# A change to a kernel

A Trainium2 kernel in raw Bass. Each change is traced through the code before it is run; then its result is given, and at the end why.

## The inputs

From the reference program:

~~~python
kernel_name = 'mk_early_fusion_d1_tok_img768_r4_c4f79b'
~~~

The reference program's inputs, by name, type and shape:

~~~text
x: float32 [4, 3, 96, 96]
txt: float32 [4, 512, 192]
L0_tok_curve: int32 [256, 2]
L0_tok_proj_w: float32 [192, 3]
L0_tok_proj_b: float32 [192]
L0_attn_Wq: float32 [192, 768]
L0_attn_Wk: float32 [192, 768]
L0_attn_Wv: float32 [192, 384]
L0_attn_Wg: float32 [192, 384]
L0_attn_Wo: float32 [384, 192]
L0_attn_gn_weight: float32 [384]
L0_attn_gn_bias: float32 [384]
L0_ffn_P: float32 [8, 192, 16]
L0_ffn_C: float32 [8, 64, 16]
L0_ffn_W1: float32 [8, 64, 16, 32]
L0_ffn_b1: float32 [8, 64, 32]
L0_ffn_W2: float32 [8, 64, 32, 16]
L0_ffn_b2: float32 [8, 64, 16]
L0_ffn_G1: float32 [128, 64]
L0_ffn_g1b: float32 [64]
L0_ffn_G2: float32 [64, 192]
L0_ffn_g2b: float32 [192]
~~~

## The kernel

This version passes the check below. Parts that the changes do not touch are left out, as marked.

~~~python
from contextlib import ExitStack
import concourse.bass as bass
from concourse import mybir
F32 = mybir.dt.float32
BF16 = mybir.dt.bfloat16
I32 = mybir.dt.int32
ALU = mybir.AluOpType
ACT = mybir.ActivationFunctionType
AXX = mybir.AxisListType.X
P = 128
B, CIN, IMG = 4, 3, 96
NPATCH, TXT, D = 256, 512, 192
D2 = D - P
T = NPATCH + TXT
CH = T // P
TILES = B * CH
PAIRS = TILES // 2
H, DQK, DV = 6, 128, 64
QK = H * DQK
HV = H * DV
VP = HV // P
S, R, M, TOPK, HID, GH = 8, 16, 64, 4, 32, 64
# ... lines 23 to 29 left out
JBANK, PBANK, TBANK, WBANK, YBANK = 2, 3, 4, 5, 7
TAKEN = -2.0 ** 100
# ... lines 32 to 35 left out
def fused_layer(nc, t):
# ... lines 37 to 42 left out
    with ExitStack() as ctx:
        def alloc(stack, name, shape, dt=F32):
            return stack.enter_context(nc.sbuf_tensor(name, shape, dt))
        def sb(name, shape, dt=F32):
            return alloc(ctx, name, shape, dt)
        def sem(name):
            return ctx.enter_context(nc.semaphore(name))
        h = sb("h", [P, TILES, D])
        ident = sb("ident", [P, P])
# ... lines 52 to 59 left out
        zT = sb("zT", [P, B * T])
# ... lines 61 to 65 left out
        gmv = sb("gmv", [P, B, VP, 2])
        gm = sb("gm", [P, 2, VP, 2])
        gtmp = sb("gtmp", [P, 6, 2, VP])
        gscale = sb("gscale", [P, B, VP])
        gbias = sb("gbias", [P, B, VP])
# ... lines 71 to 74 left out
        HALF = TILES // 2
# ... lines 76 to 103 left out
        with ExitStack() as region:
# ... lines 105 to 108 left out
            curve_bc = alloc(region, "curve_bc", [IMG, NPATCH, 2], I32)
# ... lines 110 to 112 left out
            iota_x = alloc(region, "iota_x", [P, IMG])
            row_hot = alloc(region, "row_hot", [IMG, NPATCH])
            col_hot = alloc(region, "col_hot", [P, 2, IMG])
            pix = alloc(region, "pix", [P, 2, B * CIN + 1])
            pixT = alloc(region, "pixT", [B * CIN + 1, 2, P])
            wblk = alloc(region, "wblk", [B * CIN + 1, B * D])
        gap_b = ctx.enter_context(nc.sbuf_tensor("region_b", [P, 2 * HALF * VP * P], F32))
        with ExitStack() as region:
            wcat = alloc(region, "wcat", [P, 2, 2 * QK + 2 * HV])
            rope = alloc(region, "rope", [P, CH, 4, P])
# ... lines 123 to 137 stand in the diff
            ring = alloc(region, "ring", [P, RING, BLK])
            wbc = alloc(region, "wbc", [P, 4, 2, BLK])
            wT_odd = alloc(region, "wT_odd", [P, 4, BLK])
            w2cur = alloc(region, "w2cur", [P, 8, 4, 32])
            b2w = alloc(region, "b2w", [P, S, 32])
            sel = alloc(region, "sel", [P, 2, P], BF16)
# ... lines 144 to 147 left out
        ps = ctx.enter_context(nc.psum_tensor("ps", [P, 8 * 512], F32))
        def bank(n, a=0, b=512, p0=0, p1=P):
            return ps[p0:p1, n * 512 + a:n * 512 + b]
        block = ctx.enter_context(nc.Block())
        names = ("zeroed ld_img ld_text ld_row ld_col ld_wblk ld_q ld_k ld_vg ld_rope0 ld_rope1 ld_small ld_osc fill_set ld_mid ld_late ld_sel ld_w1 ld_scr0 ld_scr1 st_w1 st_z hot seen picked_s pix_t pixt_s img image "
                 "st1 st2 ln_var ln_std ln_done xn_d xn_t xn_e "
                 "q_full k_full v_full g_full rq rk aq ak v_out g_out turned kept sc m st_full st_out at_full o_out dchain "
# ... lines 155 to 163 left out
        def sums_before(k):
            return 2 * (k - k // CH)
        def attention_over(eng):
            eng.wait_ge(s["o_out"], TILES)
            eng.wait_ge(s["g_out"], TILES)
            eng.wait_ge(s["st_out"], sums_before(PAIRS))
        def gates_of(tile):
            blk, col = divmod(tile, 4)
            return (wT_odd if blk % 2 else wT_even)[:, :, col * P:col * P + P]
        def z_parts_of(blk):
            return zp[:, :, :]
        def outs(a, b, step=1):
            half = a // HALF
            return (oT_a, oT_b)[half][:, a - half * HALF:b - half * HALF:step, :, :]
        def gated(a, b):
            half = a // HALF
            return (gate_a, gate_b)[half][:, a - half * HALF:b - half * HALF, :, :]
# ... lines 181 to 184 left out
        def _(sp):
            sp.dma_start(xim.rearrange("p (n x) -> p n x", x=IMG),
                         t["x"].rearrange("b c y x -> y (b c) x")).then_inc(s["ld_img"], 16)
            sp.dma_start(curve_bc[:, :, :], _bcast(t["curve"], IMG)).then_inc(s["ld_row"], 16)
# ... lines 189 to 191 left out
            sp.dma_start(ident[:, :], t["ident"]).then_inc(s["ld_wblk"], 16)
            sp.dma_start(wblk[:, :], t["wblk"]).then_inc(s["ld_wblk"], 16)
            def load_wcat(what, a, b):
                sp.dma_start(wcat[:, 0, a:b], t["wcat"][0:P, a:b]).then_inc(s[what], 16)
                for x in range(2):
                    sp.dma_start(wcat[D2 * x:D2 * x + D2, 1, a:b], t["wcat"][P:D, a:b]).then_inc(s[what], 16)
            for b in range(B):
# ... lines 199 to 202 left out
            sp.dma_start(rope[:, 0:2, :, :], t["rope"][:, 0:2, :, :]).then_inc(s["ld_rope0"], 16)
# ... lines 204 to 209 left out
            sp.dma_start(rope[:, 2:CH, :, :], t["rope"][:, 2:CH, :, :]).then_inc(s["ld_rope1"], 16)
            for dst, src in ((gnw[:, :], t["gnw"]), (gnb[:, :], t["gnb"]),
# ... lines 212 to 214 left out
                sp.dma_start(dst, src).then_inc(s["ld_mid"], 16)
            sp.dma_start(w1f[:, :], t["w1"]).then_inc(s["ld_w1"], 16)
            sp.dma_start(b1f[:, :], t["b1"]).then_inc(s["ld_w1"], 16)
            sp.dma_start(w_parts[:, :, :, :, :, 3, :].rearrange("a j t r m n -> (a j t r m) n").bitcast(F32),
                         t["zeros"].to_broadcast([S * M // 2, B * T // 2])).then_inc(s["zeroed"], 16)
# ... lines 220 to 227 left out
            def store_rows(tile):
                sp.wait_ge(s["wT_done"], tile + 1)
                blk, col = divmod(tile, 4)
# ... lines 231 to 257 left out
            def load_w2(i, half):
                if i > 0:
                    sp.wait_ge(s["second_done"], 8 * (i - 1) + 4 * half + 4)
                sp.dma_start(w2cur[:, 4 * half:4 * half + 4, :, :].rearrange("p q j r -> p (q j r)"),
                             t["w2"][i % 4, :, 512 * half:512 * half + 512]).then_inc(s["w2_hi" if half else "w2_lo"], 16)
# ... lines 263 to 288 left out
            for dst, src in ((b2w[:, :, :], t["b2"]), (g1[:, :, :], t["g1"]), (g1b[:, 0:1], t["g1b"]), (g2[:, :], t["g2"])):
                sp.dma_start(dst, src).then_inc(s["ld_late"], 16)
# ... lines 291 to 332 left out
        def _(pe):
            def keep_warm(n, to):
                for _ in range(n):
                    pe.matmul(bank(to), vn[:, 0, 0:2, :].rearrange("p e v -> p (e v)"),
                              vn[:, :, :, :].rearrange("p a e v -> p (a e v)")[:, 0:512], start=True, stop=True)
# ... lines 338 to 341 left out
            for n in range(2):
                for k in range(3):
                    mm = pe.matmul(bank(3 * n + k, 0, 384), row_hot[:, n * P:n * P + P],
                                   xim[:, 384 * k:384 * k + 384], start=True, stop=True)
                mm.then_inc(s["seen"], 1)
            def turn_pix(n):
                pe.wait_ge(s["picked_s"], n + 1)
                pe.transpose(bank(6 + n, 0, P, 0, B * CIN + 1), pix[:, n, :], ident[:, :]).then_inc(s["pix_t"], 1)
# ... lines 350 to 362 left out
            def xn_turn(k):
                pe.wait_ge(s["xn_d"], k + 1)
                for n in range(3):
                    mm = pe.transpose(bank(7, n * P, n * P + P), xn[:, n, :], ident[:, :])
                mm.then_inc(s["xn_t"], 1)
            def whole(to, k, x, col, n):
                for a in range(0, n, 512):
                    w = min(512, n - a)
                    pe.matmul(bank(to + a // 512, 0, w), xnT[:, k % 2, x, :], wcat[:, 0, col + a:col + a + w],
                              start=True, stop=False)
            def rest(to, step, k, col, n):
                for a in range(0, n, 512):
                    w = min(512, n - a)
                    for x in range(2):
                        mm = pe.matmul(bank(to + step * x + a // 512, 0, w), xnT[D2 * x:D2 * x + D2, k % 2, 2, :],
                                       wcat[D2 * x:D2 * x + D2, 1, col + a:col + a + w], start=False, stop=True)
                return mm
            def queries(k, x):
# ... lines 381 to 387 stand in the diff
                for x in range(2):
                    pe.wait_ge(s["rq"], 2 * k + x + 1)
                    whole(2 * x, k, x, QK, QK)
                rest(0, 2, k, QK, QK).then_inc(s["k_full"], 1)
            def values(k):
                if k == 0:
                    pe.wait_ge(s["ld_vg"], 16 * 3)
                pe.wait_ge(s["rk"], 2 * k + 1)
                for x in range(2):
                    whole(x, k, x, 2 * QK, HV)
                rest(0, 1, k, 2 * QK, HV).then_inc(s["v_full"], 1)
            def gates(k):
                pe.wait_ge(s["rk"], 2 * k + 2)
                for x in range(2):
                    for g in range(VP):
                        col = 2 * QK + HV + g * P
                        pe.matmul(bank(2 + x, g * P, g * P + P), wcat[:, 0, col:col + P], xnT[:, k % 2, x, :],
                                  start=(g == 0), stop=False, skip_group_check=True)
                for g in range(VP):
                    col = 2 * QK + HV + g * P
                    for x in range(2):
                        mm = pe.matmul(bank(2 + x, g * P, g * P + P), wcat[D2 * x:D2 * x + D2, 1, col:col + P],
                                       xnT[D2 * x:D2 * x + D2, k % 2, 2, :], start=False, stop=True,
# ... lines 411 to 440 stand in the diff
                if k % CH:
                    pe.wait_ge(s["st_out"], sums_before(k))
                for g in range(VP):
                    for part in range(2 if k % CH else 1):
                        for e in range(2):
                            o = bank(4 + x, g * P, g * P + P, e * DV, e * DV + DV)
                            if part == 0:
# ... lines 448 to 454 stand in the diff
                pe.wait_ge(s["ld_small"], 16 * 3)
                pe.wait_ge(s["gn_in"], bb + 1)
                pe.matmul(bank(to, 0, 12), halves[:, :], gmv[:, 2 * bb:2 * bb + 2, :, :].rearrange("p b g k -> p (b g k)"),
                          start=True, stop=True).then_inc(s["gn_m"], 1)
            def gn_spread(bb, to):
                pe.wait_ge(s["gn_dev"], bb + 1)
                pe.matmul(bank(to, 0, 6), halves[:, :], gtmp[:, 1, :, :].rearrange("p b g -> p (b g)"),
                          start=True, stop=True).then_inc(s["gn_v"], 1)
            def wo_pair(k, to):
# ... lines 464 to 468 left out
                for x in range(2):
                    for g in range(VP):
                        mm = pe.matmul(bank(to, x * D, x * D + D), v[:, x, g, :], wo[:, g, :], start=(g == 0),
                                       stop=(g == VP - 1))
                mm.then_inc(s["wo_s"], 1)
            def turn_x2(k, to):
                pe.wait_ge(s["x2_d"], k + 1)
                for x in range(2):
                    n = 2 * (k % 2) + x
                    pe.transpose(bank(to, x * P, x * P + P), x2[:, n, 0:P], ident[:, :])
                    mm = pe.transpose(bank(to, 256 + x * P, 256 + x * P + P, 0, D2), x2[:, n, P:D], ident[:, :])
                mm.then_inc(s["x2_t"], 1)
            def project_z(blk, to):
                pe.wait_ge(s["x2_e"], 2 * blk + 2)
                pe.matmul(bank(to), pw[:, 0, :], x2T[:, 0, :], start=True, stop=False)
                pe.matmul(bank(to), pw[0:D2, 1, :], x2T[0:D2, 1, :], start=False, stop=True).then_inc(s["z_s"], 1)
            def scores(tile, to):
                mm = pe.matmul(bank(to), zT[:, tile * P:tile * P + P], cblk[:, :], start=True, stop=True)
                mm.then_inc(s["s_full"], 1)
            def turn_gates(tile, to):
                pe.wait_ge(s["p_w"], LENT + tile + 1)
                for g in range(4):
                    mm = pe.transpose(bank(to, g * P, g * P + P),
                                      wn[:, 2 * g:2 * g + 2, :].rearrange("p s m -> p (s m)"), ident[:, :])
                mm.then_inc(s["t_full"], 1)
# ... lines 494 to 496 left out
            for k in range(PAIRS):
                p = k - 1
                last = p >= 0
                if last:
                    turn(p, 0)
                if k == 11:
                    pe.wait_ge(s["res"], 5)
                    turn_gates(1, 7)
                queries(k, 0)
# ... lines 506 to 512 stand in the diff
                    turn_x2(0, 7)
                if k == 10:
                    pe.wait_ge(s["res"], 3)
                    scores(1, 7)
                if k == 11:
# ... lines 518 to 539 left out
                if last:
                    if p % CH < CH - 1:
# ... lines 542 to 573 left out
            pe.wait_ge(s["v_out"], TILES)
# ... lines 575 to 581 left out
            pe.wait_ge(s["g_out"], TILES)
# ... lines 583 to 614 left out
            def first(g, j):
                i, n, blk, a, kt = place(g)
                to = (0, 1, JBANK, TBANK)[j]
                col = kt * (32 * HID) + n * P
# ... lines 619 to 639 left out
            def duo_gates(g):
# ... lines 641 to 647 left out
                for j in range(2):
                    q = 32 * ((n // 2 + j) % 4)
                    mm = pe.matmul(bank(WBANK + j), sel[q:q + 32, n % 2, :], wst[q:q + 32, i % 2, j, :],
                                   start=True, stop=True)
                mm.then_inc(s["duo_w"], 1)
            def second(g):
# ... lines 654 to 669 left out
                for j in range(4):
                    mm = pe.matmul(bank(YBANK, 0, 512, 32 * j, 32 * j + 32), w2cur[:, n, j, :],
                                   ring[:, (4 * g + j) % RING, :],
                                   start=False, stop=(n == 7 and kt == 1), skip_group_check=True)
                mm.then_inc(s["second_done"], 1)
            def first_final(blk, to):
                pe.wait_ge(s["y_kept"], 2 * blk + 2)
                for a in range(2):
                    mm = pe.matmul(bank(to, 0, 512, 0, GH), g1[:, a, :], ysum[:, 2 * blk + a, :],
                                   start=(a == 0), stop=(a == 1))
                mm.then_inc(s["u_full"], 1)
            def second_final(blk, half, to):
                pe.wait_ge(s["u_done"], blk + 1)
                if 2 * blk + half > 0:
                    pe.wait_ge(s["fin_h"], 2 * blk + half)
                for n in range(2):
                    col = (2 * half + n) * P
                    mm = pe.matmul(bank(to, n * D, n * D + D), uT[:, col:col + P], g2[:, :], start=True, stop=True)
                mm.then_inc(s["o_full"], 1)
# ... lines 689 to 740 left out
        def _(act):
            act.wait_ge(s["fill_set"], 1)
            act.activation(act_carrier[:, :], act_carrier[:, :], ACT.Sqrt)
            def pix_out(n):
                act.wait_ge(s["pix_t"], n + 1)
                act.copy(pixT[:, n, :], bank(6 + n, 0, P, 0, B * CIN + 1)).then_inc(s["pixt_s"], 1)
            def image_out(m, n, k):
                act.wait_ge(s["img"], m)
                act.copy(h[:, 12 * k + 2 * n:12 * k + 2 * n + 2, :],
# ... lines 750 to 759 left out
            def xn_out(k):
                act.wait_ge(s["xn_t"], k + 1)
                if k > 1:
                    act.wait_ge(s["g_full"], k - 1)
                act.copy(xnT[:, k % 2, :, :], bank(7, 0, 3 * P).rearrange("p (x n) -> p x n", x=3)).then_inc(s["xn_e"], 1)
            def keep(k, x):
# ... lines 766 to 772 stand in the diff
            def load_w1(a):
                lo = 4 * a
                for n, k in enumerate((0, 1, 0, 2, 0, 1)):
                    act.dma_start(w1st[R * n:R * n + R, lo:lo + 4, :],
                                  w1_parts[k, 4 * a * R:4 * a * R + 4 * R, :]
                                  .rearrange("(s r) n -> r s n", r=R)).then_inc(s["ld_scr1" if a else "ld_scr0"], 16)
# ... lines 779 to 782 left out
            def normed(bb, half):
                act.wait_ge(s["gn_done"], bb + 1)
                for x in range(2):
                    b = 2 * bb + x
                    first = 12 * bb + 6 * half + x
                    for g in range(VP):
                        v = outs(first, first + 5, 2)[:, :, g, :]
                        mm = act.activation(v, v, ACT.Identity, bias=gbias[:, b, g:g + 1], scale=gscale[:, b, g:g + 1])
                mm.then_inc(s["yn"], 1)
            def x2_make(k, n):
# ... lines 793 to 795 left out
                for x in range(2):
                    tile = 2 * k + x
                    mm = act.activation(x2[:, 2 * (k % 2) + x, :], h[:, tile, :], ACT.Identity,
                                        bias=shift[:, tile:tile + 1], scale=rstd[:, tile:tile + 1])
                mm.then_inc(s["x2_d"], 1)
            def x2_out(k, at):
# ... lines 802 to 804 left out
                col = (k % 2) * 2 * P
                act.copy(x2T[:, 0, col:col + 2 * P], bank(at, 0, 2 * P))
                act.copy(x2T[0:D2, 1, col:col + 2 * P], bank(at, 2 * P, 4 * P, 0, D2)).then_inc(s["x2_e"], 1)
            def z_out(blk, at):
                act.wait_ge(s["z_s"], blk + 1)
                act.copy(zT[:, blk * BLK:blk * BLK + BLK], bank(at)).then_inc(s["z_e"], 1)
            def z_high(blk):
# ... lines 812 to 814 left out
                act.copy(z_parts_of(blk)[:, 0, :], zT[:, blk * BLK:blk * BLK + BLK]).then_inc(s["z_hi"], 1)
            def z_mid(blk):
                act.wait_ge(s["z_r"], blk + 1)
                act.copy(z_parts_of(blk)[:, 1, :], zr[:, :]).then_inc(s["z_mid"], 1)
            def copy_scores(tile, at):
# ... lines 820 to 822 left out
                act.copy(sc[:, :, 0:M], bank(at).rearrange("p (s m) -> p s m", m=M)).then_inc(s["s_copied"], 1)
# ... lines 824 to 826 left out
            def keep_gates(tile, at):
# ... lines 828 to 831 left out
                act.copy(gates_of(tile), bank(at).rearrange("p (g n) -> p g n", g=4)).then_inc(s["wT_done"], 1)
# ... lines 833 to 835 left out
            act.activation(act_carrier[:, :], ident[:, 0:1], ACT.Silu)
            for k in range(PAIRS):
# ... lines 838 to 847 left out
                if k == 1:
                    act.wait_ge(s["ld_w1"], 32)
                    act.copy(w1p[:, 0, :], w1f[:, :])
                    act.copy(b1p[:, 0, :], b1f[:, :]).then_inc(s["b_hi"], 1)
                if k == 3:
                    act.wait_ge(s["b_r"], 1)
                    act.copy(w1p[:, 1, :], w1f[:, :])
                    act.copy(b1p[:, 1, :], b1f[:, :]).then_inc(s["b_mid"], 1)
# ... lines 856 to 879 left out
                for x in range(2):
                    act.wait_ge(s["g_full"], k + 1)
                    act.activation(gated(2 * k + x, 2 * k + x + 1).rearrange("p o g n -> p (o g n)"), bank(2 + x, 0, 384),
                                   ACT.Silu).then_inc(s["g_out"], 1)
# ... lines 884 to 915 left out
            def keep_y(m):
                act.wait_ge(s["second_done"], 16 * m + 16)
                act.copy(ysum[:, m, :], bank(YBANK)).then_inc(s["y_kept"], 1)
# ... lines 919 to 962 left out
        def _(dve):
            links = [0]
            def link(ins):
                links[0] += 1
                ins.then_inc(s["dchain"], 1)
# ... lines 968 to 970 left out
            dve.tensor_scalar(row_hot[:, :], curve_bc[:, :, 1], iota_p[0:IMG, 0:1], None, ALU.is_equal).then_inc(s["hot"], 1)
            dve.wait_ge(s["ld_col"], 16 * 2)
            link(dve.tensor_copy(curve_f[:, :, :], curve_n[:, :, :]))
            for n in range(2):
                ins = dve.tensor_scalar(col_hot[:, n, :], iota_x[:, :], curve_f[:, n, 0:1], None, ALU.is_equal)
            link(ins)
            for n in range(2):
                dve.wait_ge(s["seen"], n + 1)
                link(dve.tensor_tensor(picked.rearrange("p (k b x) -> p k b x", k=3, x=IMG),
                                       ps[:, 3 * n * 512:(3 * n + 3) * 512].rearrange("p (k f) -> p k f", k=3)[:, :, 0:384]
                                       .rearrange("p k (b x) -> p k b x", x=IMG),
                                       _mid2(col_hot[:, n, :], 3, 4), ALU.mult))
                dve.tensor_reduce(pix[:, n, 0:B * CIN], picked.rearrange("p (n x) -> p n x", x=IMG), AXX,
                                  ALU.add).then_inc(s["picked_s"], 1)
# ... lines 985 to 993 left out
            def variances(a, b):
                st = stats[:, a:b, :]
                l0, l1, l2 = lns[:, 0, a:b], lns[:, 1, a:b], lns[:, 2, a:b]
                link(dve.tensor_tensor(l0, st[:, :, 1], st[:, :, 4], ALU.add))
                link(dve.tensor_scalar(mean[:, a:b], l0, 0.5, None, ALU.mult))
                link(dve.tensor_tensor(l1, st[:, :, 1], st[:, :, 4], ALU.subtract))
                link(dve.tensor_tensor(l0, l1, l1, ALU.mult))
                link(dve.tensor_tensor(l1, st[:, :, 2], st[:, :, 5], ALU.add))
                link(dve.tensor_scalar(l1, l1, 1.0 / D, EPS, ALU.mult, ALU.add))
                dve.scalar_tensor_tensor(l2, l0, 0.25, l1, ALU.mult, ALU.add).then_inc(s["ln_var"], 1)
# ... lines 1004 to 1006 left out
            def shifts(n, a, b):
                inverses(n, a, b)
                dve.scalar_tensor_tensor(shift[:, a:b], mean[:, a:b], -1.0, rstd[:, a:b], ALU.mult,
                                         ALU.mult).then_inc(s["ln_done"], 1)
# ... lines 1011 to 1013 left out
            def xn_make(k):
                if k > 0:
                    dve.wait_ge(s["xn_t"], k)
                for x in range(2):
                    n = 2 * k + x
                    dve.tensor_scalar(xn[:, x, :], h[:, n, 0:P], mean[:, n:n + 1], rstd[:, n:n + 1],
                                      ALU.subtract, ALU.mult)
                    ins = dve.tensor_scalar(xn[:, 2, D2 * x:D2 * x + D2], h[:, n, P:D], mean[:, n:n + 1],
                                            rstd[:, n:n + 1], ALU.subtract, ALU.mult)
                ins.then_inc(s["xn_d"], 1)
            xn_make(0)
            dve.wait_ge(s["image"], 4)
            tile_stats(texts[6:])
            tile_stats(range(12, 16))
            dve.wait_ge(s["st1"], TILES)
# ... lines 1029 to 1052 stand in the diff
                    dve.wait_ge(s["ld_small"], 16 * 3)
                else:
                    dve.wait_ge(s["at_full"], 2 * (k - 1) + x + 1)
                    dve.wait_ge(s["st_full"], sums_before(k - 1) + (x + 1) * ((k - 1) % CH < CH - 1))
                dve.tensor_tensor(vn[:, x, :, :], bank(x, 0, HV).rearrange("p (h v) -> p h v", v=DV),
                                  _last(vscale[:, k % CH, :], DV), ALU.mult).then_inc(s["v_out"], 1)
            def add_sums(k, x):
                dve.wait_ge(s["st_full"], sums_before(k) + x + 1)
                if k > 0:
                    dve.wait_ge(s["at_full"], 2 * (k - 1) + x + 1)
                new = state[:, (k + 1) % 2, x, :, :].rearrange("p h v -> p (h v)")
                old = state[:, k % 2, x, :, :].rearrange("p h v -> p (h v)")
                two, four = bank(4 + x, 384, 512), bank(6, x * 256, x * 256 + 256)
                if k % CH == 0:
                    dve.tensor_copy(new[:, 0:2 * DV], two)
                    dve.tensor_copy(new[:, 2 * DV:], four).then_inc(s["st_out"], 1)
                else:
                    dve.wait_ge(s["st_out"], sums_before(k))
                    dve.tensor_tensor(new[:, 0:2 * DV], two, old[:, 0:2 * DV], ALU.add)
                    dve.tensor_tensor(new[:, 2 * DV:], four, old[:, 2 * DV:], ALU.add).then_inc(s["st_out"], 1)
            def mask(k, x):
                dve.wait_ge(s["sc"], 2 * k + 2)
                if k > 0:
                    dve.wait_ge(s["at_full"], 2 * (k - 1) + x + 1)
                col = 4 * 512 + x * QK
                dve.tensor_tensor(pT[:, x, :, :], ps[:, col:col + QK].rearrange("p (h n) -> p h n", n=P),
                                  _mid(causal[:, :], H), ALU.mult).then_inc(s["m"], 1)
            def outputs(k, x):
                dve.wait_ge(s["at_full"], 2 * k + x + 1)
                if k == 0:
                    dve.wait_ge(s["ld_osc"], 16)
                dve.tensor_tensor(outs(2 * k + x, 2 * k + x + 1).rearrange("p o g n -> p (o g n)"), bank(4 + x, 0, HV),
                                  oscale[:, k % CH, :, :].rearrange("p g n -> p (g n)"), ALU.mult).then_inc(s["o_out"], 1)
            def group_stats(k):
                dve.wait_ge(s["o_out"], 2 * k + 2)
                for x in range(2):
                    for g in range(VP):
                        ins = dve.bn_stats(gns[:, 2 * k + x, g, :], outs(2 * k + x, 2 * k + x + 1)[:, 0, g, :])
                ins.then_inc(s["st1"], 1)
            def gn_aggr(bb):
                dve.wait_ge(s["st1"], TILES + 6 * bb + 6)
                for x in range(2):
                    first = 12 * bb + x
                    for g in range(VP):
                        ins = dve.bn_aggr(gmv[:, 2 * bb + x, g, :], gns[:, first:first + 11:2, g, :])
                ins.then_inc(s["gn_in"], 1)
            def gn_dev(bb, at):
                dve.wait_ge(s["gn_m"], bb + 1)
                mv = gmv[:, 2 * bb:2 * bb + 2, :, :]
                link(dve.tensor_copy(gm[:, :, :, :], bank(at, 0, 12).rearrange("p (b g k) -> p b g k", b=2, g=VP)))
                link(dve.tensor_tensor(gtmp[:, 0, :, :], mv[:, :, :, 0], gm[:, :, :, 0], ALU.subtract))
                dve.tensor_tensor(gtmp[:, 1, :, :], gtmp[:, 0, :, :], gtmp[:, 0, :, :], ALU.mult).then_inc(s["gn_dev"], 1)
                link(dve.tensor_scalar(gtmp[:, 4, :, :], gm[:, :, :, 1], EPS, None, ALU.add))
            def gn_var(bb, at):
                dve.wait_ge(s["gn_v"], bb + 1)
                dve.tensor_tensor(gtmp[:, 2, :, :], bank(at, 0, 6).rearrange("p (b g) -> p b g", b=2), gtmp[:, 4, :, :],
                                  ALU.add).then_inc(s["gn_var"], 1)
            def gn_scale(bb):
# ... lines 1111 to 1114 left out
                link(dve.tensor_tensor(sc_, gtmp[:, 0, :, :], _mid(gnw[:, :], 2), ALU.mult))
                link(dve.tensor_tensor(gtmp[:, 5, :, :], gm[:, :, :, 0], sc_, ALU.mult))
                dve.tensor_tensor(bi, _mid(gnb[:, :], 2), gtmp[:, 5, :, :], ALU.subtract).then_inc(s["gn_done"], 1)
            def gate_mul(k):
# ... lines 1119 to 1123 left out
                dve.tensor_tensor(v, v, gated(2 * k, 2 * k + 2).rearrange("p a g n -> p (a g n)"),
                                  ALU.mult).then_inc(s["yg_e"], 1)
            def normed(half):
                bb = 1
                dve.wait_ge(s["gn_done"], bb + 1)
                for x in range(2):
                    b = 2 * bb + x
                    first = 12 * bb + x
                    for g in range(VP):
                        v = outs(first, first + 5, 2)[:, :, g, :]
                        ins = dve.tensor_scalar(v, v, gscale[:, b, g:g + 1], gbias[:, b, g:g + 1], ALU.mult, ALU.add)
                ins.then_inc(s["yn_dve"], 1)
            def residual(k, at):
                dve.wait_ge(s["wo_s"], k + 1)
                v = h[:, 2 * k:2 * k + 2, :].rearrange("p a e -> p (a e)")
                dve.tensor_tensor(v, bank(at, 0, 2 * D), v, ALU.add).then_inc(s["res"], 1)
# ... lines 1140 to 1155 left out
            def largest(tile, g0, g1):
# ... lines 1157 to 1160 left out
                for g in range(g0, g1):
                    ins = dve.max(top8[:, g, :], sc[:, g, 0:M])
                if g1 < S:
                    return
                ins.then_inc(s["t_top"], 1)
# ... lines 1166 to 1169 left out
            def mark(tile, g0, g1):
# ... lines 1171 to 1174 left out
                for g in range(g0, g1):
                    ins = dve.match_replace(mr[:, g, :], top8[:, g, :], sc[:, g, :], TAKEN)
                if g1 == S:
                    ins.then_inc(s["t_mr"], 1)
            def normaliser(tile):
                dve.wait_ge(s["e_done"], tile + 1)
                dve.wait_ge(s["p_w"], LENT + tile)
                dve.tensor_reduce(norm[:, 0, :], dist[:, S * M:].rearrange("p (s k) -> p s k", k=TOPK), AXX,
                                  ALU.add).then_inc(s["n_done"], 1)
                dve.wait_ge(s["n_done"], LENT + tile * 2 + 1)
                dve.reciprocal(norm[:, 1, :], norm[:, 0, :]).then_inc(s["n_done"], 1)
            def chosen_exps(tile):
                dve.wait_ge(s["t_mr"], LENT + tile + 1)
                dve.wait_ge(s["e_done"], tile + 1)
                dve.scalar_tensor_tensor(mr[:, :, 0:M], mr[:, :, 0:M], TAKEN,
                                         dist[:, 0:S * M].rearrange("p (s m) -> p s m", m=M),
                                         ALU.is_equal, ALU.mult).then_inc(s["p_em"], 1)
            for k in range(PAIRS):
                p = k - 1
                last = p >= 0
                if k + 1 < PAIRS:
                    xn_make(k + 1)
                if k == 9:
                    shifts(3, 0, 4)
                if k == 10:
                    residual(2, 7)
# ... lines 1201 to 1208 stand in the diff
                if k == 7:
                    gn_dev(0, 7)
                if k == 8:
                    gate_mul(0)
                if k == 9:
                    gate_mul(2)
                if k == 10:
                    chosen_exps(0)
                    normaliser(0)
# ... lines 1218 to 1225 stand in the diff
                    residual(0, 7)
                if k == 9:
                    gate_mul(4)
                if k == 10:
                    residual(3, 7)
                    mark(1, 0, S)
# ... lines 1232 to 1236 left out
                if last:
                    outputs(p, 0)
                    if p % CH < CH - 1:
                        add_sums(p, 0)
                    outputs(p, 1)
                    if p % CH < CH - 1:
# ... lines 1243 to 1303 left out
            def finish(blk, half, at):
                dve.wait_ge(s["o_full"], 2 * blk + half + 1)
                v = h[:, 4 * blk + 2 * half:4 * blk + 2 * half + 2, :].rearrange("p k e -> p (k e)")
                dve.tensor_tensor(v, bank(at, 0, 2 * D), v, ALU.add).then_inc(s["fin_h"], 1)
            for g in range(GROUPS):
# ... lines 1309 to 1314 left out
                dve.tensor_tensor(v, ps[:, WBANK * 512:WBANK * 512 + 1024], v, ALU.mult).then_inc(s["duo_done"], 1)
                dve.wait_ge(s["two_gelu"], g + 1)
                dve.wait_ge(s[f"spread{g % 4}"], 16 * (g // 4 + 1))
                dve.tensor_tensor(ring[:, slot + 2, :], bank(JBANK), wbc[:, g % 4, 0, :],
                                  ALU.mult).then_inc(s["two_done"], 1)
# ... lines 1320 to 1350 left out
        def _(pool):
            pool.memset(act_carrier[:, :], 1.0)
            pool.memset(vn[:, :, :, :], 0.0).then_inc(s["fill_set"], 1)
            for n in lent:
                pool.nop().then_inc(s[n], LENT)
            def rest_of_w1(c):
                a = c * BLK
                pool.tensor_tensor(w1f[:, a:a + BLK], w1f[:, a:a + BLK], w1p[:, 0, a:a + BLK], ALU.subtract)
# ... lines 1359 to 1372 stand in the diff
                else:
                    pool.wait_ge(s["yn"], min(3, k // 3 + 1))
                v = outs(2 * k, 2 * k + 2).rearrange("p a g n -> p (a g n)")
                pool.tensor_tensor(v, v, gated(2 * k, 2 * k + 2).rearrange("p a g n -> p (a g n)"),
                                   ALU.mult).then_inc(s["yg_o"], 1)
# ... lines 1378 to 1394 left out
            def weights(tile):
# ... lines 1396 to 1399 left out
                pool.tensor_tensor(wn[:, :, :], mr[:, :, 0:M], _last(norm[:, 1, :], M), ALU.mult).then_inc(s["p_w"], 1)
# ... lines 1401 to 1412 left out
            def x2_make(k):
                pool.wait_ge(s["ln_done"], 3)
                pool.wait_ge(s["x2_t"], k - 1)
                for x in range(2):
                    tile = 2 * k + x
                    ins = pool.tensor_scalar(x2[:, 2 * (k % 2) + x, :], h[:, tile, :], mean[:, tile:tile + 1],
                                             rstd[:, tile:tile + 1], ALU.subtract, ALU.mult)
                ins.then_inc(s["x2_d"], 1)
            for k in range(PAIRS):
                if k == 10:
# ... lines 1423 to 1439 stand in the diff
                if k == 9:
                    gate_mul(3)
                if k == 10:
                    weights(0)
                    distances(1)
                if k == 11:
# ... lines 1446 to 1462 stand in the diff
                if k == 10:
                    weights(1)
                    high_part(0)
                    low_parts(0)
                if k == 11:
# ... lines 1468 to 1486 left out
            for g in range(GROUPS):
# ... lines 1488 to 1492 left out
                pool.tensor_tensor(ring[:, slot, :], ring[:, slot, :], wbc[:, g % 4, 1, :], ALU.mult).then_inc(s["tri_done"], 1)
# ... lines 1494 to 1505 left out
def _mid(v, n):
    return v.rearrange("p (o d) -> p o d", o=1).to_broadcast([v.shape[0], n, v.shape[1]])
# ... lines 1508 to 1513 left out
def constants():
    import numpy as np
    pos = np.arange(T, dtype=np.float64)
    half = DQK // 2
    inv = 1.0 / 10000.0 ** (np.arange(half) / half)
    angle = (pos[:, None] * inv[None, :].astype(np.float32)).astype(np.float32).astype(np.float64)
    zeta = (np.arange(half) + half) / DQK
    grow = zeta[None, :] ** (pos[:, None] / 512.0)
    tabs = []
    for decay in (grow, 1.0 / grow):
# ... lines 1524 to 1529 stand in the diff
    osc = np.repeat(osc.reshape(VP, 2, 1, T), DV, 2).reshape(VP, P, CH, P).transpose(1, 2, 0, 3)
    vsc = (gamma[None, :] ** -pos[:, None]).reshape(CH, P, H).transpose(1, 0, 2)
    sel = np.zeros((4, 32, 2, 4, HID), np.uint16)
    for m in range(8):
        sel[:, 4 * m:4 * m + 3, m // 4, m % 4, :] = 0x3F80
    halves = np.kron(np.eye(2), np.ones((DV, DV))) / DV
    f = np.float32
    return {"rope": rope.astype(f), "oscale": osc.astype(f), "vscale": vsc.astype(f),
            "causal": np.triu(np.ones((P, P))).astype(f), "ident": np.eye(P, dtype=f),
            "sel": sel.reshape(P, 2 * P).view(f), "halves": halves.astype(f),
            "zeros": np.zeros((1, B * T // 2), f), "iota_p": np.arange(P, dtype=f)[:, None], "iota_x": np.tile(np.arange(IMG, dtype=f), (P, 1)),
            "ones": np.full((3, 2048), 0x3F803F80, dtype=np.uint32).view(f)}
def layouts(i):
    import numpy as np
    g = {k: np.asarray(v) for k, v in i.items()}
    f = np.float32
    wblk = np.zeros((B * CIN + 1, B * D), f)
    for b in range(B):
        wblk[CIN * b:CIN * b + CIN, D * b:D * b + D] = g["L0_tok_proj_w"].T
        wblk[B * CIN, D * b:D * b + D] = g["L0_tok_proj_b"]
    cblk = np.zeros((S, R, S, M), f)
    for k in range(S):
        cblk[k, :, k, :] = g["L0_ffn_C"][k].T
    w2 = np.zeros((2, 2, 8, 4, P, 32), f)
    for k in range(S):
        v = g["L0_ffn_W2"][k].reshape(2, 8, 4, HID, R)
        if k % 4 >= 2:
            v = v.transpose(0, 1, 3, 2, 4)
        w2[k // 4, :, :, k % 4, :, 0:R] = v.reshape(2, 8, P, R)
    w2 = w2.transpose(0, 1, 4, 2, 3, 5)
    w1 = g["L0_ffn_W1"].transpose(0, 2, 1, 3).copy()
    b1 = g["L0_ffn_b1"].copy()
    for k in (2, 3, 6, 7):
        w1[k] = w1[k].reshape(R, M // 4, 4, HID).transpose(0, 1, 3, 2).reshape(R, M, HID)
        b1[k] = b1[k].reshape(M // 4, 4, HID).transpose(0, 2, 1).reshape(M, HID)
    b2 = np.zeros((2, M, S, 32), f)
    for k in range(S):
        b2[k % 2, :, k, 0:R] = g["L0_ffn_b2"][k]
    g1 = np.zeros((4, 32, 2, GH), f)
    g1[:, 0:R] = g["L0_ffn_G1"].reshape(2, 4, R, GH).transpose(1, 2, 0, 3)
    return {
        "x": g["x"], "txt": g["txt"], "curve": g["L0_tok_curve"], "wblk": wblk,
        "wcat": np.concatenate([g["L0_attn_Wq"], g["L0_attn_Wk"], g["L0_attn_Wv"], g["L0_attn_Wg"]], 1),
        "wo": g["L0_attn_Wo"], "gnw": g["L0_attn_gn_weight"].reshape(VP, P).T,
        "gnb": g["L0_attn_gn_bias"].reshape(VP, P).T,
        "pw": g["L0_ffn_P"].transpose(1, 0, 2).reshape(D, S * R), "cblk": cblk.reshape(P, S * M),
        "w1": w1.reshape(P, M * HID), "b1": b1.reshape(P, P),
        "w2": w2.reshape(4, P, 1024), "b2": b2.reshape(P, S, 32), "g1": g1.reshape(P, 2, GH),
        "g1b": g["L0_ffn_g1b"].reshape(GH, 1), "g2": np.concatenate([g["L0_ffn_G2"], g["L0_ffn_g2b"][None]], 0),
    }
def kernel(**inputs):
    import concourse.bacc as bacc
    import numpy as np
# ... lines 1583 to 1585 left out
    for name, a in {**layouts(inputs), **constants()}.items():
        a = np.ascontiguousarray(a)
        arrays[f"in_{name}"] = a
        aps[name] = nc.dram_tensor(f"in_{name}", a.shape, mybir.dt.from_np(a.dtype), kind="ExternalInput").ap()
    aps["out"] = nc.dram_tensor("out_h", (B, T, D), F32, kind="ExternalOutput").ap()
# ... lines 1591 to 1593 left out
~~~

## The check

Each version is built for the chip and then run in the instruction-level simulator with its race detector on. The run must end, and the outputs must be finite and agree with the reference within bounds. A version can fail by a data race, a semaphore race, a deadlock, NaN or inf, wrong values, a read of memory that it has not written, or a refusal by the build. The simulator fills memory that was never written with NaN and refuses most reads of bytes that still belong to an earlier tile. The race detector takes semaphore waits and drains, with what follows from them, as order. Queue order serves between TensorE's matmuls and transposes, except in the row-tile case below; on another engine it does not order a compute instruction's write after an earlier compute instruction's read, whatever the distance. It also counts as data races, when nothing orders them, two engines on one PSUM bank and 32-partition quadrant, reads included; two matmuls from different row tiles of one tiling mode into one bank and quadrant; and two Pool instructions in which different Q7 cores both read or both write the same 16 partitions, the cores being counted from each operand's start partition. A wait on an engine's compute instruction covers its earlier compute instructions. Most reads of SBUF or PSUM bytes last written under another tensor's name are refused, padding included.

## Change 1, to the kernel above

~~~diff
--- before.py
+++ after.py
@@ -123,15 +123,18 @@
             oscale = alloc(region, "oscale", [P, CH, VP, P])
             vscale = alloc(region, "vscale", [P, CH, H])
             causal = alloc(region, "causal", [P, P])
-            t1 = alloc(region, "t1", [P, 4, H, DQK])
-            t2 = alloc(region, "t2", [P, 4, H, DQK])
-            qkT = alloc(region, "qkT", [P, 2, 2 * H, P])
+            t1q = alloc(region, "t1q", [P, 2, H, P])
+            t1k = alloc(region, "t1k", [P, 2, H, DQK])
+            t2q = alloc(region, "t2q", [P, 2, H, P])
+            t2k = alloc(region, "t2k", [P, 2, H, DQK])
+            qT = alloc(region, "qT", [P, 2, H, P])
+            kT = alloc(region, "kT", [P, 2, H, P])
             pT = alloc(region, "pT", [P, 2, H, P])
             vn = alloc(region, "vn", [P, 2, H, DV])
             state = alloc(region, "state", [P, 2, 2, H, DV])
             xn = alloc(region, "xn", [P, 3, P])
             xnT = alloc(region, "xnT", [P, 2, 3, P])
-            xim = t1[0:IMG, 0:2, :, :].rearrange("p a h d -> p (a h d)")[:, 0:B * CIN * IMG]
+            xim = t1q[0:IMG, :, :, :].rearrange("p h a n -> p (h a n)")[:, 0:B * CIN * IMG]
             picked = pT[:, :, :, :].rearrange("p a h d -> p (a h d)")[:, 0:B * CIN * IMG]
         with ExitStack() as region:
             w1st = alloc(region, "w1st", [P, S, M * HID], BF16)
@@ -381,7 +384,18 @@
                 pe.wait_ge(s["xn_e"], k + 1)
                 if k > 0:
                     pe.wait_ge(s["g_out" if x else "v_out"], 2 * k)
-                whole(2 * x, k, x, 0, QK)
+                for e in range(H):
+                    at = 2 * x * 512 + e * P
+                    pe.matmul(ps[:, at:at + P], wcat[:, 0, e * P:e * P + P], xnT[:, k % 2, x, :],
+                              start=(e % 4 == 0), stop=False, skip_group_check=True)
+            def query_rests(k):
+                for e in range(H):
+                    for x in range(2):
+                        at = 2 * x * 512 + e * P
+                        mm = pe.matmul(ps[:, at:at + P], wcat[D2 * x:D2 * x + D2, 1, e * P:e * P + P],
+                                       xnT[D2 * x:D2 * x + D2, k % 2, 2, :], start=False, stop=True,
+                                       skip_group_check=True)
+                mm.then_inc(s["q_full"], 1)
             def keys(k):
                 if k == 0:
                     pe.wait_ge(s["ld_k"], 16 * 3)
@@ -411,30 +425,29 @@
                                        skip_group_check=True)
                 mm.then_inc(s["g_full"], 1)
             def turn(k, x):
-                pe.wait_ge(s["aq"], 2 * k + x + 1)
                 pe.wait_ge(s["ak"], 2 * k + x + 1)
                 if x == 0 and k > 0:
                     pe.wait_ge(s["o_out"], 2 * k)
                     pe.wait_ge(s["st_out"], sums_before(k))
                 if x == 1:
                     pe.wait_ge(s["kept"], 2 * k + 1)
-                for kind in range(2):
-                    for e in range(H):
-                        col = 4 * 512 + (kind * H + e) * P
-                        mm = pe.transpose(ps[:, col:col + P], t1[:, 2 * x + kind, e, :], ident[:, :])
+                for e in range(H):
+                    col = 4 * 512 + (x * H + e) * P
+                    mm = pe.transpose(ps[:, col:col + P], t1k[:, x, e, :], ident[:, :])
                 mm.then_inc(s["turned"], 1)
             def heads(k, x):
                 pe.wait_ge(s["kept"], 2 * k + 2)
+                pe.wait_ge(s["aq"], 2 * k + x + 1)
                 for e in range(H):
                     col = 4 * 512 + (x * H + e) * P
-                    mm = pe.matmul(ps[:, col:col + P], qkT[:, x, H + e, :], qkT[:, x, e, :], start=True, stop=True)
+                    mm = pe.matmul(ps[:, col:col + P], kT[:, x, e, :], qT[:, x, e, :], start=True, stop=True)
                 mm.then_inc(s["sc"], 1)
             def sums(k, x):
                 pe.wait_ge(s["v_out"], 2 * k + 2)
                 pe.wait_ge(s["m"], 2 * k + 2)
                 for e in range(H):
                     o = bank(4 + x, 384 + e * DV, 448 + e * DV) if e < 2 else bank(6, x * 256 + (e - 2) * DV, x * 256 + (e - 1) * DV)
-                    mm = pe.matmul(o, t1[:, 2 * x + 1, e, :], vn[:, x, e, :], start=True, stop=True)
+                    mm = pe.matmul(o, t1k[:, x, e, :], vn[:, x, e, :], start=True, stop=True)
                 mm.then_inc(s["st_full"], 1)
             def outputs(k, x):
                 pe.wait_ge(s["m"], 2 * k + 2)
@@ -448,7 +461,7 @@
                                 mm = pe.matmul(o, vn[:, x, 2 * g + e, :], pT[:, x, 2 * g + e, :], start=True,
                                                stop=(k % CH == 0))
                             else:
-                                mm = pe.matmul(o, state[:, k % 2, x, 2 * g + e, :], qkT[:, x, 2 * g + e, :],
+                                mm = pe.matmul(o, state[:, k % 2, x, 2 * g + e, :], qT[:, x, 2 * g + e, :],
                                                start=False, stop=True)
                 mm.then_inc(s["at_full"], 1)
             def gn_mean(bb, to):
@@ -506,7 +519,7 @@
                 queries(k, 1)
                 if last:
                     turn(p, 1)
-                rest(0, 2, k, 0, QK).then_inc(s["q_full"], 1)
+                query_rests(k)
                 if k == 7:
                     gn_mean(0, 7)
                 if k == 9:
@@ -766,7 +779,8 @@
                 act.wait_ge(s["turned"], 2 * k + x + 1)
                 if k > 0:
                     act.wait_ge(s["at_full"], 2 * (k - 1) + x + 1)
-                act.copy(qkT[:, x, :, :].rearrange("p h n -> p (h n)"), ps[:, 4 * 512:4 * 512 + 2 * QK]).then_inc(s["kept"], 1)
+                col = 4 * 512 + x * QK
+                act.copy(kT[:, x, :, :].rearrange("p h n -> p (h n)"), ps[:, col:col + QK]).then_inc(s["kept"], 1)
             def gn_root(bb):
                 act.wait_ge(s["gn_var"], bb + 1)
                 act.activation(gtmp[:, 3, :, :], gtmp[:, 2, :, :], ACT.Sqrt).then_inc(s["gn_std"], 1)
@@ -1029,24 +1043,32 @@
             variances(4, TILES)
             inverses(2, 4, TILES)
             dve.wait_ge(s["ld_rope0"], 16)
-            def rotate(k, x, kind):
-                what = "qk"[kind]
+            def rotate_queries(k, x):
+                c = k % CH
+                hd = DQK // 2
+                src = ps[:, 2 * x * 512:2 * x * 512 + QK].rearrange("p (h n) -> p h n", n=P)
+                dve.wait_ge(s["q_full"], k + 1)
+                if k == 2 and x == 0:
+                    dve.wait_ge(s["ld_rope1"], 16)
+                if k > 0:
+                    dve.wait_ge(s["aq"], 2 * (k - 1) + x + 1)
+                dve.tensor_tensor(t1q[:, x, :, :], src, _mid(rope[:, c, 0, :], H), ALU.mult)
+                dve.tensor_tensor(t2q[0:hd, x, :, :], src[hd:P, :, :], _mid(rope[hd:P, c, 1, :], H), ALU.mult)
+                dve.tensor_tensor(t2q[hd:P, x, :, :], src[0:hd, :, :], _mid(rope[0:hd, c, 1, :], H),
+                                  ALU.mult).then_inc(s["rq"], 1)
+            def rotate_keys(k, x):
                 c = k % CH
                 src = ps[:, 2 * x * 512:2 * x * 512 + QK].rearrange("p (h d) -> p h d", d=DQK)
-                dve.wait_ge(s[what + "_full"], k + 1)
-                if k == 2 and x == 0 and kind == 0:
-                    dve.wait_ge(s["ld_rope1"], 16)
+                dve.wait_ge(s["k_full"], k + 1)
                 if k > 0:
-                    dve.wait_ge(s["a" + what], 2 * (k - 1) + x + 1)
+                    dve.wait_ge(s["ak"], 2 * (k - 1) + x + 1)
                     dve.wait_ge(s["turned"], 2 * (k - 1) + x + 1)
-                if k > 0 and kind == 1:
                     dve.wait_ge(s["st_full"], sums_before(k - 1) + (x + 1) * ((k - 1) % CH < CH - 1))
-                n = 2 * x + kind
                 hd = DQK // 2
-                dve.tensor_tensor(t1[:, n, :, :], src, _mid(rope[:, c, 2 * kind, :], H), ALU.mult)
-                dve.tensor_tensor(t2[:, n, :, 0:hd], src[:, :, hd:], _mid(rope[:, c, 2 * kind + 1, 0:hd], H), ALU.mult)
-                dve.tensor_tensor(t2[:, n, :, hd:], src[:, :, 0:hd], _mid(rope[:, c, 2 * kind + 1, hd:], H),
-                                  ALU.mult).then_inc(s["r" + what], 1)
+                dve.tensor_tensor(t1k[:, x, :, :], src, _mid(rope[:, c, 2, :], H), ALU.mult)
+                dve.tensor_tensor(t2k[:, x, :, 0:hd], src[:, :, hd:], _mid(rope[:, c, 3, 0:hd], H), ALU.mult)
+                dve.tensor_tensor(t2k[:, x, :, hd:], src[:, :, 0:hd], _mid(rope[:, c, 3, hd:], H),
+                                  ALU.mult).then_inc(s["rk"], 1)
             def values(k, x):
                 dve.wait_ge(s["v_full"], k + 1)
                 if k == 0:
@@ -1201,8 +1223,8 @@
                     mark(0, 0, S)
                 if k == 11:
                     residual(4, 7)
-                rotate(k, 0, 0)
-                rotate(k, 1, 0)
+                rotate_queries(k, 0)
+                rotate_queries(k, 1)
                 if last:
                     mask(p, 0)
                     mask(p, 1)
@@ -1218,8 +1240,8 @@
                     largest(1, 0, S)
                 if k == 11:
                     largest(2, 0, S)
-                rotate(k, 0, 1)
-                rotate(k, 1, 1)
+                rotate_keys(k, 0)
+                rotate_keys(k, 1)
                 if k == 7:
                     gn_var(0, 7)
                 if k == 8:
@@ -1359,14 +1381,17 @@
             def low_of_w1(c):
                 a = c * BLK
                 pool.tensor_tensor(w1p[:, 2, a:a + BLK], w1f[:, a:a + BLK], w1p[:, 1, a:a + BLK], ALU.subtract)
-            def rotated(k, x, kind):
-                what = "qk"[kind]
-                n = 2 * x + kind
-                pool.wait_ge(s["r" + what], 2 * k + x + 1)
-                pool.tensor_tensor(t1[:, n, :, :].rearrange("p h d -> p (h d)"),
-                                   t1[:, n, :, :].rearrange("p h d -> p (h d)"),
-                                   t2[:, n, :, :].rearrange("p h d -> p (h d)"),
-                                   ALU.add).then_inc(s["a" + what], 1)
+            def rotated_keys(k, x):
+                pool.wait_ge(s["rk"], 2 * k + x + 1)
+                v = t1k[:, x, :, :].rearrange("p h d -> p (h d)")
+                pool.tensor_tensor(v, v, t2k[:, x, :, :].rearrange("p h d -> p (h d)"), ALU.add).then_inc(s["ak"], 1)
+            def rotated_queries(k, x):
+                pool.wait_ge(s["rq"], 2 * k + x + 1)
+                if k > 0:
+                    pool.wait_ge(s["at_full"], 2 * (k - 1) + x + 1)
+                pool.tensor_tensor(qT[:, x, :, :].rearrange("p h n -> p (h n)"),
+                                   t1q[:, x, :, :].rearrange("p h n -> p (h n)"),
+                                   t2q[:, x, :, :].rearrange("p h n -> p (h n)"), ALU.add).then_inc(s["aq"], 1)
             def gate_mul(k):
                 if k in (6, 7, 8):
                     pool.wait_ge(s["yn_dve"], 1)
@@ -1423,17 +1448,13 @@
                     distances(0)
                 if k == 11:
                     z_rest(0)
-                rotated(k, 0, 0)
                 if k == 2:
                     pool.wait_ge(s["b_hi"], 1)
                     rest_of_w1(0)
+                    rest_of_w1(1)
                 if k == 4:
                     pool.wait_ge(s["b_mid"], 1)
                     low_of_w1(0)
-                rotated(k, 1, 0)
-                if k == 2:
-                    rest_of_w1(1)
-                if k == 4:
                     low_of_w1(1)
                 if k == 8:
                     gate_mul(1)
@@ -1446,17 +1467,19 @@
                     distances(2)
                     high_part(1)
                     low_parts(1)
-                rotated(k, 0, 1)
+                rotated_keys(k, 0)
+                rotated_keys(k, 1)
                 if k == 2:
                     rest_of_w1(2)
+                    rest_of_w1(3)
                 if k == 4:
                     low_of_w1(2)
-                rotated(k, 1, 1)
+                    low_of_w1(3)
+                rotated_queries(k, 0)
+                rotated_queries(k, 1)
                 if k == 2:
-                    rest_of_w1(3)
                     pool.tensor_tensor(b1f[:, :], b1f[:, :], b1p[:, 0, :], ALU.subtract).then_inc(s["b_r"], 1)
                 if k == 4:
-                    low_of_w1(3)
                     pool.tensor_tensor(b1p[:, 2, :], b1f[:, :], b1p[:, 1, :], ALU.subtract).then_inc(s["w1_lo"], 1)
                 if k == 9:
                     gate_mul(5)
@@ -1524,6 +1547,8 @@
         c, sn = np.cos(angle) * decay, np.sin(angle) * decay
         tabs += [np.concatenate([c, c], 1), np.concatenate([-sn, sn], 1)]
     rope = np.stack(tabs, 1).reshape(CH, P, 4, P).transpose(1, 0, 2, 3)
+    turned = [tabs[0], np.concatenate([tabs[1][:, half:], tabs[1][:, :half]], 1)]
+    rope[:, :, 0:2, :] = np.stack(turned, 1).reshape(CH, P, 2, P).transpose(3, 0, 2, 1)
     gamma = 1.0 - 2.0 ** (-(5.0 + np.arange(H)))
     row = (1 - gamma[:, None] ** (pos[None, :] + 1)) / (1 - gamma[:, None])
     osc = gamma[:, None] ** pos[None, :] / np.sqrt(row) * DQK ** -0.5
~~~

### Trace

1. The hunks, in order.
   - Allocations: `t1`, `t2`, `qkT` become `t1q`, `t1k`, `t2q`, `t2k`, `qT`, `kT`, and `xim` now views `t1q`.
   - PE `queries`: six 128-column products per x into banks 2x and 2x+1. New `query_rests` increments `q_full`.
   - PE `turn`, `heads`, `sums`, `outputs`: `turn` transposes keys only, into columns (x*H+e)*P from bank 4. `heads` gains the wait on `aq`.
   - PE loop: `rest` becomes `query_rests(k)`.
   - ACT `keep`: copies 768 columns into `kT`.
   - DVE: `rotate` splits into `rotate_queries` and `rotate_keys`, and the loop calls change to match.
   - Pool: `rotated` splits, `rotated_queries` writes `qT` after a wait on `at_full`, and the w1 chunks move.
   - Constants: rope planes 0 and 1 are stored transposed.

2. Space and names. Per partition the old total was 3 × 12288 = 36864 bytes; the new total is 6 × 6144 = 36864. `pT` and later offsets stay put. `xim` needs 4*3*96 = 1152 elements, and `t1q` gives 2*6*128 = 1536. The DMA writes it under `t1q` and PE reads it under `t1q`. DVE first overwrites it in `rotate_queries(0, 0)`, after `dve.wait_ge(s["seen"], n + 1)` for n = 1, which covers both groups of xim matmuls.

3. Query products. `wcat[:, 0, e*P:e*P+P]` is K=128 by M=128 and `xnT[:, k % 2, x, :]` is K=128 by N=128, so the output is [query dim, token]. Do the start flags lose a sum? For x=0, e=0 starts bank 0 and e=4 starts bank 1. Columns for e=1..3 and e=5 find clear bits and overwrite, as the Trainium skill's PSUM page states for one `first_mm` per bank with disjoint columns. `query_rests` then has start=False throughout and adds. Bank 7 traffic and `turn(p, 1)` in banks 5 and 6 do not clear banks 0 to 3.

4. Do row tiles collide in `query_rests`? x=0 uses rows 0–63 into banks 0 and 1; x=1 uses rows 64–127 into banks 2 and 3. Each bank receives a single row tile. Against the previous trip, values x=1 put rows 64–127 into bank 1, but `v_out` ≥ 2k stands before `queries(k, 0)`. Gates x=0 put rows 0–63 into bank 2, and `g_out` ≥ 2k stands before `queries(k, 1)`. Those waits remain.

5. Query rotation arithmetic. The stack of `turned` is [T, 2, 128]; the reshape to (CH, P, 2, P) and transpose(3, 0, 2, 1) give [dim, chunk, plane, token]. Plane 1 is [sn, -sn] after the swap. `t2q[0:hd]` takes q[64:128] times `rope[hd:P]` = -sn. `t2q[hd:P]` takes q[0:64] times sn. The old table [-sn, sn] gave q[d+64]*(-sn) and q[d-64]*sn, the same. `_mid` keeps 64 partitions and repeats over 6 heads, and key planes 2 and 3 are untouched.

6. Legality of the half-partition DVE operations. Both inputs start at partition 64 (or 0), one in PSUM and one in SBUF, so there is neither a second PSUM input nor a pair of SBUF inputs. The output starts in another quadrant. The vector page's model treats output and input start quadrants separately, each against those of the earlier instructions, and a mismatch there only holds the instruction back. Extents of 64 from 0 or 64 fit the 128 partitions. Pool operands all start at partition 0 over 128 partitions, so the cores stay on their own rows.

7. Buffer reuse for queries. At k=1, x=0, DVE waits `aq` ≥ 1 before writing `t1q` and `t2q`; that is Pool's read of trip 0. PE no longer reads `t1q`, so the dropped `turned` wait protected nothing there. Pool waits `rq` ≥ 2k+x+1, carried by the third DVE operation and covering the first two. For `qT` at k=1, x=0, Pool waits `at_full` ≥ 1. That is the end of PE `outputs(0, 0)`, which also covers the earlier `heads(0, 0)`. At k=11, x=1 the wait is 22, pair 10's last output. `ld_rope1` is awaited at k=2 before chunk 2 is read, and the keys come later on the same engine.

8. Buffer reuse for keys. `rotate_keys` waits `ak`, `turned` and `st_full` for pair k-1 before rewriting `t1k`; those cover Pool, the transposes and `sums`. At k=6, where pair 5 has no sums, the count is sums_before(5) = 10 with nothing added, and `turned` covers the only reader. `keep(k, x)` waits `at_full` of pair k-1 before rewriting `kT`.

9. Banks 4 to 6. `turn(k, 0)` fills columns 0–767: bank 4 and bank 5 up to 256. `turn(k, 1)` fills 768–1535: the rest of bank 5 and bank 6. Can PE write bank 5 while ACT copies its first half? No: `pe.wait_ge(s["kept"], 2 * k + 1)` remains at x=1. `heads` waits `kept` ≥ 2k+2, so both copies are done before scores overwrite those banks. DVE readers of the previous pair are covered by `o_out` and `st_out` in `turn(k, 0)`, which precedes `turn(k, 1)`. `keep` reads exactly the 768 columns that its own turn wrote.

10. Is the `aq` wait removed from `turn` replaced? `heads` reads `qT` after `aq` ≥ 2k+x+1. The state matmul in `outputs` reads it too, later on PE and behind `m`, which follows `sc`.

11. Does Pool's new wait close a circle? In trip k Pool runs `rotated_keys(k)`, then waits `at_full` of pair k-1. PE issues that in trip k once `m` for k-1 arrives. `mask(k-1)` stands on DVE between `rotate_queries(k)` and `rotate_keys(k)`, and it needs `heads(k-1)`, hence `aq` of Pool trip k-1, which needs `at_full` of pair k-2 from PE trip k-1. Each link goes to an earlier trip or an earlier place. `keys`, `values` and `gates` in trip k need `rq` or `rk`, not `aq` of k. For k=0 Pool has no `at_full` wait. PE's order inside lines 518 to 573 is left out, but no printed wait in it needs `aq` of k.

12. Moved w1 work. At k=2 Pool waits `b_hi`, raised in ACT trip 1; at k=4 it waits `b_mid`, raised in ACT trip 3 after `b_r` from the end of Pool trip 2. `rest_of_w1` still covers chunks 0–3 before `b_r`, and `low_of_w1` covers 0–3 before `w1_lo`. The now later `rotated_queries(2)` before `b_r` needs PE trip 2 only, which ACT trip 2 feeds before ACT trip 3 waits. No circle.

13. The later region lies over these buffers. `attention_over` waits `o_out` ≥ 24, behind every `heads` and `outputs`, and so behind the last accesses to `qT` and `kT`. Loads gated otherwise sit on left-out lines, so nothing is concluded from them.

14. No fault was found in the printed lines. The riskiest access is Pool's write of `qT[:, x]` while PE may still read the previous pair's queries; `pool.wait_ge(s["at_full"], 2 * (k - 1) + x + 1)` closes it. Remaining doubt lies in the left-out loop order and the shifted-partition DVE form. The forecast is that the version passes.

Verdict before the run: it passes the check (chance of passing: 86 in 100).

### Result

The version passed the check.

## Why change 1 passed

A near version failed with a data race:

~~~text
PsumBankConflict: PSUM bank conflict (core 0): PE WRITE(ps) and the earlier PE WRITE(ps) both use PSUM bank 0, partitions 0-31, and nothing orders them: the earlier instruction is PE instruction #29 and engine PE is only synchronized with PE instructions through #22. PSUM collision: two Tensor Engine matmuls from different row tiles (stationary operands at SBUF partitions 0 and 64, tiling mode 64x128) write the same PSUM bank quadrant (partitions 0-127 and 0-127) without ordering. The PE array runs different row tiles of one tiling mode concurrently; on trn2 this is NRT error 1004 (PSUM_COLLISION) at 4 or more fp32 columns per matmul and silently wrong sums at 1-2 columns.
[cut]
~~~

From that version to this one (the hunks that bear on the fault; 8 others are left out):

~~~diff
--- before.py
+++ after.py
@@ -381,17 +381,17 @@
                                        wcat[D2 * x:D2 * x + D2, 1, col + a:col + a + w], start=False, stop=True)
                 return mm
-            def queries(k, a, b):
+            def queries(k, x):
                 pe.wait_ge(s["xn_e"], k + 1)
                 if k > 0:
-                    pe.wait_ge(s["g_out" if b > 4 else "v_out"], 2 * k)
-                for e in range(a, b):
-                    pe.matmul(bank(e // 2, e % 2 * 256, e % 2 * 256 + 256), wcat[:, 0, e * P:e * P + P],
-                              xnT[:, k % 2, 0:2, :].rearrange("p x n -> p (x n)"), start=True, stop=False,
-                              skip_group_check=True)
+                    pe.wait_ge(s["g_out" if x else "v_out"], 2 * k)
+                for e in range(H):
+                    at = 2 * x * 512 + e * P
+                    pe.matmul(ps[:, at:at + P], wcat[:, 0, e * P:e * P + P], xnT[:, k % 2, x, :],
+                              start=(e % 4 == 0), stop=False, skip_group_check=True)
             def query_rests(k):
-                for order in ((0, 4), (2, 0), (4, 2), (1, 5), (3, 1), (5, 3)):
-                    for x, e in enumerate(order):
-                        at = e % 2 * 256 + x * P
-                        mm = pe.matmul(bank(e // 2, at, at + P), wcat[D2 * x:D2 * x + D2, 1, e * P:e * P + P],
+                for e in range(H):
+                    for x in range(2):
+                        at = 2 * x * 512 + e * P
+                        mm = pe.matmul(ps[:, at:at + P], wcat[D2 * x:D2 * x + D2, 1, e * P:e * P + P],
                                        xnT[D2 * x:D2 * x + D2, k % 2, 2, :], start=False, stop=True,
                                        skip_group_check=True)
~~~

The place most easily broken is the half-contraction pass of the query products: stationary operands `wcat[D2 * x:D2 * x + D2, 1, ...]` start at partition 0 for x=0 and 64 for x=1, two row tiles that TensorE may run together. The rule, in the message and on the Trainium skill's PSUM page, is that different row tiles of one tiling mode must not write one PSUM bank and quadrant unordered. Here `at = 2 * x * 512 + e * P` keeps x=0 in banks 0 and 1 and x=1 in banks 2 and 3, so alternating x inside the e loop never puts both tiles in one bank.

The near version used `bank(e // 2, at, at + P)` with `at = e % 2 * 256 + x * P`, which places both x in each of banks 0 to 2. Its `order` pairs only spaced them: x=0, e=0 writes bank 0 first, and x=1, e=0 writes bank 0 as the fourth matmul, with no wait between. The message reports row tiles at partitions 0 and 64 both writing bank 0; likely that pair. Spacing in the queue is not order across row tiles.

The start flags also hold: `start=(e % 4 == 0)` opens each bank once, and later columns find clear bits.

On a chip. No chip run of this version is shown, and a pass in the simulator leaves that open.

The trace in hindsight. The forecast was right. Step 4 decided it: x=0 to banks 0 and 1, x=1 to banks 2 and 3, with the `v_out` and `g_out` waits before reuse. Step 11 does not name the wait `if k % CH: pe.wait_ge(s["st_out"], sums_before(k))` in `outputs`, but its link holds: `turn` at x=0 has already waited for the same count of `st_out`, and `m` of that pair cannot arrive before that turn. The printed lines do not show the order of PE calls in lines 518 to 573, on which steps 7 and 11 rest. Step 13 leaves later loads open. The pass settles those doubts, and the DVE shifted-partition form, for the simulator only.

To carry over. When a matmul's contraction is split over partitions 0–63 and 64–127, compute the PSUM bank and quadrants of each half's output: unordered matmuls from the two row tiles of one tiling mode need different banks or quadrants, and spacing them in the queue does not count.
